# A change to a kernel

A Trainium2 kernel in raw Bass for eight cores. Each change is traced through the code before it is run; then its result is given, and at the end why.

## The inputs

From the reference program:

~~~python
kernel_name = 'mk_seq_preln_d1_jaxref_4096_1a0668'
def setup_inputs(seed: int = 0):
    np.random.seed(seed)
    _w = jnp.asarray
    def _L0_attn_setup():
        import jax, jax.numpy as jnp
        import numpy as np
        H = 4096
        D = H // 4
        key = jax.random.key(seed)
        k1, k2, k3, k4, k5 = jax.random.split(key, 5)
        x = jax.random.normal(k1, (4, 4096, H), dtype=jnp.float32)
        s_in = 1.0 / np.sqrt(H)
        Wqkv = jax.random.normal(k2, (H, 3 * D), dtype=jnp.float32) * s_in
        bqkv = jax.random.normal(k3, (3 * D,), dtype=jnp.float32) * 0.01
        Wo = jax.random.normal(k4, (D, H), dtype=jnp.float32) * (1.0 / np.sqrt(D))
        bo = jax.random.normal(k5, (H,), dtype=jnp.float32) * 0.01
        return {'x': x, 'Wqkv': Wqkv, 'bqkv': bqkv, 'Wo': Wo, 'bo': bo}
    _L0_attn_in = _L0_attn_setup()
    def _L0_ffn_setup():
        import jax, jax.numpy as jnp
        import numpy as np
        GROUP = 128
        def dequant(q, scales, zeros):
            out_dim, in_dim = q.shape
            g = in_dim // GROUP
            w = (q.astype(jnp.float32).reshape(out_dim, g, GROUP) - zeros[:, :, None]) * scales[:, :, None]
            return w.reshape(out_dim, in_dim)
        key = jax.random.key(seed)
        ks = jax.random.split(key, 10)
        H, I = (4096, 11008)
        B, S = (64, 1)
        inp = {'x': jax.random.normal(ks[0], (B, S, H), dtype=jnp.float32), 'gate_qweight': jax.random.randint(ks[1], (I, H), 0, 16, dtype=jnp.int32), 'gate_scales': jax.random.uniform(ks[2], (I, H // GROUP), dtype=jnp.float32) * 0.02, 'gate_zeros': jax.random.uniform(ks[3], (I, H // GROUP), dtype=jnp.float32) * 16.0, 'up_qweight': jax.random.randint(ks[4], (I, H), 0, 16, dtype=jnp.int32), 'up_scales': jax.random.uniform(ks[5], (I, H // GROUP), dtype=jnp.float32) * 0.02, 'up_zeros': jax.random.uniform(ks[6], (I, H // GROUP), dtype=jnp.float32) * 16.0, 'down_qweight': jax.random.randint(ks[7], (H, I), 0, 16, dtype=jnp.int32), 'down_scales': jax.random.uniform(ks[8], (H, I // GROUP), dtype=jnp.float32) * 0.02, 'down_zeros': jax.random.uniform(ks[9], (H, I // GROUP), dtype=jnp.float32) * 16.0}
        return inp
    _L0_ffn_in = _L0_ffn_setup()
    _d = {
        "L0_attn_x": _L0_attn_in["x"],
        "L0_attn_Wqkv": _L0_attn_in["Wqkv"],
        "L0_attn_bqkv": _L0_attn_in["bqkv"],
        "L0_attn_Wo": _L0_attn_in["Wo"],
        "L0_attn_bo": _L0_attn_in["bo"],
        "L0_ffn_gate_qweight": _L0_ffn_in["gate_qweight"],
        "L0_ffn_gate_scales": _L0_ffn_in["gate_scales"],
        "L0_ffn_gate_zeros": _L0_ffn_in["gate_zeros"],
        "L0_ffn_up_qweight": _L0_ffn_in["up_qweight"],
        "L0_ffn_up_scales": _L0_ffn_in["up_scales"],
        "L0_ffn_up_zeros": _L0_ffn_in["up_zeros"],
        "L0_ffn_down_qweight": _L0_ffn_in["down_qweight"],
        "L0_ffn_down_scales": _L0_ffn_in["down_scales"],
        "L0_ffn_down_zeros": _L0_ffn_in["down_zeros"],
    }
    _x0 = _d["L0_attn_x"]
    _d["L0_attn_x"] = jax.random.normal(jax.random.fold_in(jax.random.key(seed), 1), (4, 2048, 4096), dtype=_x0.dtype)
    del _x0
    return _d
~~~

## The kernel

This version passes the check below. Parts that the changes do not touch are left out, as marked.

~~~python
import contextlib
import numpy as np
import ml_dtypes
import concourse.bass as bass
import concourse.mybir as mybir
from concourse.bass_utils import run_bass_kernel_spmd
F32 = mybir.dt.float32
BF16 = mybir.dt.bfloat16
U16 = mybir.dt.uint16
AF = mybir.ActivationFunctionType
ALU = mybir.AluOpType
AX = mybir.AxisListType
H = 4096
S = 2048
TOK = 1024
D = 1024
FI = 11008
NHC = H // 128
NDC = D // 128
NIC = FI // 128
EPS = 1e-5
QSCALE = 1.0 / 32.0
IKINDS = ((0, 64, 0, 2), (64, 16, 64, 8), (80, 4, 80, 32), (84, 2, 84, 64))
NM = NIC
NPR = NM // 2
U_A11, U_A12, U_A22, U_S1, U_S3, U_S2, U_S4 = range(7)
# ... lines 27 to 39 stand in the diff
    if (_jo, KCH[_ci][2]) not in DSZ:
        DSZ.append((_jo, KCH[_ci][2]))
DSZ_LAST = [max(x for x, (jo, ci) in enumerate(DST) if (jo, KCH[ci][2]) == s) for s in DSZ]
# ... lines 43 to 47 left out
def build_nc():
# ... lines 49 to 63 left out
    d_y = dram("y", [128, NHC, TOK], F32, "ExternalOutput")
    d_ha = dram("ha_scr", [128, NIC, TOK], BF16, "Internal")
    with contextlib.ExitStack() as ctx:
        def sem(name):
            return ctx.enter_context(nc.semaphore(name))
        def sems(name, n):
            return [sem(f"{name}{i}") for i in range(n)]
# ... lines 71 to 79 left out
        s_bo = const("bo_sb", 32, F32, 4)
# ... lines 81 to 86 left out
        s_grp = const("grp_sb", 128, BF16, 2)
        s_msk = const("msk_sb", 2, F32, 4)
        org = 18048
        def at(name, kib, cols, dt):
            return nc.alloc_sbuf_tensor_at(name, [128, cols], dt, offset=org + int(kib * 1024))
        s_x = [at("x0", 16, 32 * 512, BF16), at("x1", 148, 32 * 512, BF16),
               at("x2", 64, 32 * 512, BF16), at("x3", 96, 32 * 512, BF16)]
# ... lines 94 to 104 left out
        s_o = [at(f"o{i}", 180 + 2 * i, D, BF16) for i in range(2)]
        s_wo = at("wo_bf", 64, NHC * NDC * 128, BF16)
        s_xo = [at(f"xo{i}", 16 + 2 * i, 512, F32) for i in range(4)]
# ... lines 108 to 125 stand in the diff
        s_sz = [at(f"sz{i}", 176 + 2 * i, 512, F32) for i in range(2)]
        s_bf = at("b_f", 180, 256, F32)
        s_bh = at("b_h", 181, 256, BF16)
        s_bw = [at(f"b_w{i}", 181.5 + 0.5 * i, 256, BF16) for i in range(2)]
        s_xg1, s_xg2, s_xgd = (at(n, 182.5 + i, 512, BF16) for i, n in enumerate(("xg1", "xg2", "xgd")))
# ... lines 131 to 133 left out
        s_sg11, s_sg12, s_sg21, s_sg22 = (at(f"sg{i}", 193.5 + 2 * i, 512, F32) for i in range(4))
        s_hao = at("hao", 201.5, 2 * TOK, BF16)
        s_ha = at("ha", 0, NIC * TOK, BF16)
# ... lines 137 to 141 left out
        bk = [ctx.enter_context(nc.psum_tensor(f"bank{i}", [128, 512], F32)) for i in range(8)]
        ld_id, ld_grp, ld_bias, v_cst, a_bq = sem("ld_id"), sem("ld_grp"), sem("ld_bias"), sem("v_cst"), sem("a_bq")
        ld_x = [sems(f"ld_x{c}_", 4) for c in range(4)]
        ld_w, t_vu = sems("ld_w", 3), sem("t_vu")
        v_sq, t_s, a_ln, v_ln, v_nm, v_xn = (sem("v_sq"), sem("t_s"), sem("a_ln"), sem("v_ln"),
                                             sem("v_nm"), sem("v_xn"))
        t_qk, a_qk, t_v, a_v = sem("t_qk"), sem("a_qk"), sem("t_v"), sem("a_v")
        t_sc, v_mx, v_nmx, a_x, v_rs, v_ri = (sem("t_sc"), sem("v_mx"), sem("v_nmx"), sem("a_x"),
                                              sem("v_rs"), sem("v_ri"))
# ... lines 151 to 158 stand in the diff
        ld_ha, ld_dsz, ld_dst = sems("ld_ha", 11), sems("ld_dsz", 6), sems("ld_dst", 3)
# ... lines 160 to 170 stand in the diff
        def prog_sync(e):
            e.dma_start(out=s_id[:], in_=d_id).then_inc(ld_id, 16)
            e.dma_start(out=s_grp[:], in_=d_grp).then_inc(ld_grp, 16)
            e.dma_start(out=s_msk[:], in_=d_msk).then_inc(ld_grp, 16)
            def load_weights(m):
                if m >= 2:
                    e.wait_ge(v_b, 3 * (m - 2) + 1)
# ... lines 178 to 184 stand in the diff
                if n >= 4:
# ... lines 186 to 213 stand in the diff
                z = DSZ.index((jo, kind))
                if x == min(y for y, (j2, c2) in enumerate(DST) if j2 == jo and KCH[c2][2] == kind):
# ... lines 216 to 219 left out
                if x == 1:
                    e.wait_ge(t_p, T_ALL)
# ... lines 222 to 225 left out
        def prog_vector(e):
# ... lines 227 to 291 left out
            def deq(m, tile, half, out):
                e.scalar_tensor_tensor(
                    out=out[:].rearrange("p (k o) -> p k o", k=16),
                    in0=s_stg[tile][:, half * 2048:(half + 1) * 2048].rearrange("p (k o) -> p k o", k=16),
                    scalar=8.0,
                    in1=s_sz[m % 2][:, tile * 128:(tile + 1) * 128].unsqueeze(1).to_broadcast([128, 16, 128]),
                    op0=ALU.subtract, op1=ALU.mult).then_inc(v_w, 1)
            def slot_free(m, u):
                if last_reader(m, u) > 0:
                    e.wait_ge(t_p, last_reader(m, u))
            def make_a11(m):
# ... lines 303 to 334 stand in the diff
                    e.wait_ge(v_b, 3 * m)
                e.scalar_tensor_tensor(out=s_bf[:], in0=s_sz[m % 2][:, 256:512], scalar=8.0,
                                       in1=s_sz[m % 2][:, 0:256], op0=ALU.subtract, op1=ALU.mult).then_inc(v_b, 1)
                e.wait_ge(v_b, 3 * m + 1)
# ... lines 339 to 357 stand in the diff
                e.scalar_tensor_tensor(out=s_t2[t][:], in0=s2[:], scalar=1.0 / H, in1=s_t2[t][:],
                                       op0=ALU.mult, op1=ALU.subtract).then_inc(v_l2, 1)
                e.wait_ge(a_l2, 2 * t + 2)
                e.reciprocal(out=s_rs2[t][:], in_=s_t2[t][:]).then_inc(v_l2, 1)
                e.wait_ge(v_l2, 3 * t + 2)
                e.scalar_tensor_tensor(out=s_mr2[t][:], in0=s1[:], scalar=1.0 / H, in1=s_rs2[t][:],
                                       op0=ALU.mult, op1=ALU.mult).then_inc(v_l2, 1)
                e.wait_ge(v_l2, 3 * t + 3)
            e.wait_ge(v_ot, 8)
            for n in range(2 * NHC):
# ... lines 368 to 377 stand in the diff
                    make_a11(0)
                if n == 8:
                    make_a12(0)
                if n == 10:
                    make_a21(0)
# ... lines 383 to 457 stand in the diff
                if pr >= 1 and a == 1:
# ... lines 459 to 471 stand in the diff
                if m + 1 < NM:
                    make_a11(m + 1)
                    make_a12(m + 1)
                    make_a21(m + 1)
# ... lines 476 to 482 stand in the diff
                    make_s3(m + 1)
# ... lines 484 to 490 stand in the diff
                if m % 2 == 1:
                    e.wait_ge(t_p, pos("a5", m))
                    gated(m // 2, 1, bk[3], s_sg12, 3)
            def down_sub(x):
                jo, ci = DST[x]
                b, n, kind = KCH[ci]
# ... lines 497 to 501 left out
                e.tensor_tensor(
                    out=s_dtm[x % 2][:, 0:n * 128].rearrange("p (k o) -> p k o", k=n),
                    in0=s_dst[x % 3][:, 0:n * 128].rearrange("p (k o) -> p k o", k=n),
                    in1=s_dsz[z % 6][:, 128:256].unsqueeze(1).to_broadcast([128, n, 128]),
                    op=ALU.subtract).then_inc(v_ds, 1)
            def down_mul(x):
                jo, ci = DST[x]
# ... lines 509 to 524 left out
        def prog_scalar(e):
# ... lines 526 to 575 left out
            def exps(qt):
# ... lines 577 to 579 left out
                for kc in range(4):
                    e.activation(out=s_p[qt % 2][:, kc * 512:(kc + 1) * 512], in_=bk[kc][:], func=AF.Exp,
                                 bias=s_nm[:, qt:qt + 1], scale=1.0,
                                 accum_out=s_sum[:, 4 * qt + kc: 4 * qt + kc + 1]).then_inc(a_x, 1)
            exps(0)
            for qt in range(8):
# ... lines 586 to 588 left out
                e.activation(out=s_pt[qt % 2][:, 0:1024], in_=bk[4][:].bitcast(BF16), func=AF.Identity,
                             bias=0.0, scale=1.0).then_inc(a_t, 1)
# ... lines 591 to 595 left out
                for dh in range(2):
                    e.wait_ge(t_pv, 2 * qt + dh + 1)
                    e.activation(out=s_o[qt % 2][:, dh * 512:(dh + 1) * 512], in_=bk[6 + dh][:],
                                 func=AF.Identity, bias=0.0, scale=s_ri[:, qt:qt + 1]).then_inc(a_o, 1)
            def ln2_root(t):
                e.wait_ge(t_st, 2 * NHC * (t + 1))
                e.wait_ge(t_d, NHC * (t + 1))
                e.activation(out=s_t2[t][:], in_=bk[4 + t][:], func=AF.Square, bias=0.0,
                             scale=1.0 / H).then_inc(a_l2, 1)
                e.wait_ge(v_l2, 3 * t + 1)
                e.activation(out=s_t2[t][:], in_=s_t2[t][:], func=AF.Sqrt, bias=s_eps[:, 0:1],
                             scale=1.0).then_inc(a_l2, 1)
            for n in range(2 * NHC):
# ... lines 609 to 640 stand in the diff
            def silu(pr, sg, gate, a):
# ... lines 642 to 663 stand in the diff
            for jo in range(NHC):
                e.wait_ge(t_dc, DST.index((jo, 11)) + 1)
                for t in range(2):
# ... lines 667 to 669 left out
                    e.activation(out=s_acc[n % 2][:], in_=dbank(jo, t)[:], func=AF.Identity, bias=0.0,
                                 scale=1.0).then_inc(a_y, 1)
        def prog_tensor(e):
# ... lines 673 to 685 left out
            def qk_group(w, t):
# ... lines 687 to 693 left out
                for j in range(NHC):
                    if w in (0, 24):
                        e.wait_ge(v_xn, c * NHC + j + 1)
                    last = e.matmul(out=bk[(w % 2) * 2 + t][:], lhsT=s_w[w % 3][:, j * 128:(j + 1) * 128],
# ... lines 698 to 818 left out
            for n in range(2 * NHC):
# ... lines 820 to 824 left out
                for dc in range(NDC):
                    last = e.matmul(out=bk[n % 4][:],
# ... lines 827 to 829 left out
                last.then_inc(t_d, 1)
                if n >= 2:
# ... lines 832 to 845 stand in the diff
                                    rhs=b[:, j * 512:(j + 1) * 512], start=(start and j == 0), stop=(j == 15),
                                    skip_group_check=not start)
                return last
# ... lines 849 to 916 stand in the diff
                a4(m)
                if m + 1 < NM:
                    a0(m + 1)
                a5(m)
                c6(m)
            for x, (jo, ci) in enumerate(DST):
# ... lines 923 to 936 stand in the diff
            e.dma_start(out=s_bo[:], in_=d_bo).then_inc(ld_bias, 16)
            def load_x(c, i):
# ... lines 939 to 977 left out
            for jg in range(8):
                e.dma_start(out=s_wo[:, jg * 4096:(jg + 1) * 4096], in_=d_wo[jg]).then_inc(ld_wo[jg], 16)
# ... lines 980 to 986 stand in the diff
                            in_=s_hao[:].rearrange("p (k t) -> p k t", k=2)).then_inc(st_ha, 16)
            def load_ha(i):
                n = min(8, NIC - 8 * i)
                e.dma_start(out=s_ha[:, 8 * i * TOK:(8 * i + n) * TOK].rearrange("p (k t) -> p k t", k=n),
                            in_=d_ha[:, 8 * i:8 * i + n, :]).then_inc(ld_ha[i], 16)
# ... lines 992 to 1008 stand in the diff
                            accum_op=ALU.add).then_inc(st_y[n % 2], 16)
            for i in range(2):
# ... lines 1011 to 1108 left out
~~~

## The check

Each version is built for the chip and then run in the instruction-level simulator with its race detector on. The run must end, and the outputs must be finite and agree with the reference within bounds. A version can fail by a data race, a semaphore race, a deadlock, NaN or inf, wrong values, a read of memory that it has not written, or a refusal by the build. The simulator fills memory that was never written with NaN and refuses most reads of bytes that still belong to an earlier tile. The race detector takes semaphore waits and drains, with what follows from them, as order. Queue order serves between TensorE's matmuls and transposes, except in the row-tile case below; on another engine it does not order a compute instruction's write after an earlier compute instruction's read, whatever the distance. It also counts as data races, when nothing orders them, two engines on one PSUM bank and 32-partition quadrant, reads included; two matmuls from different row tiles of one tiling mode into one bank and quadrant; and two Pool instructions in which different Q7 cores both read or both write the same 16 partitions, the cores being counted from each operand's start partition. A wait on an engine's compute instruction covers its earlier compute instructions. Most reads of SBUF or PSUM bytes last written under another tensor's name are refused, padding included.

## Change 1, to the kernel above

~~~diff
--- before.py
+++ after.py
@@ -27,13 +27,16 @@
 NSLOT = 11
 def pos(k, m):
     if m == 0:
-        return {"a0": 1, "b1": 2, "c3": 3, "a2": 4, "a4": 5, "a5": 7, "c6": 8}[k]
+        return {"c11": 2, "c21": 3, "c12": 6, "c22": 7}[k]
+    if m == 1:
+        return {"a0": 1, "b1": 4, "a2": 5, "c3": 8, "a4": 9, "a5": 11, "c6": 12}[k]
     if k == "a0":
-        return 7 * m - 1
-    n = 7 * m + {"c3": 2, "a2": 3, "b1": 4, "a4": 5, "a5": 7, "c6": 8}[k]
+        return 7 * m - 4
+    n = 7 * m + {"c3": -1, "a2": 0, "b1": 1, "a4": 2, "a5": 4, "c6": 5}[k]
     return n - 1 if m == NM - 1 and k in ("a5", "c6") else n
+NORD = (7, 6, 5, 4, 3, 2, 1, 0)
 READER = {U_A11: "a0", U_A12: "b1", U_A22: "c6", U_S1: "a4", U_S3: "c3", U_S2: "a2", U_S4: "a5"}
-KCH = [(b, 8, 0) for b in range(0, 64, 8)] + [(64, 8, 1), (72, 8, 1), (80, 4, 2), (84, 2, 3)]
+KCH = [(8 * i, 8, 0) for i in (0, 1, 6, 3, 4, 2, 5, 7)] + [(64, 8, 1), (72, 8, 1), (80, 4, 2), (84, 2, 3)]
 DST = [(jo, ci) for ci in range(12) for jo in range(4)] + [(jo, ci) for jo in range(4, NHC) for ci in range(12)]
 DSZ = []
 for _jo, _ci in DST:
@@ -108,18 +111,17 @@
         s_r1c = [at(f"r1c{i}", 24 + 2 * i, 512, F32) for i in range(4)]
         s_r1b = [at(f"r1b{i}", 201.5 + i, 512, BF16) for i in range(4)]
         s_r1q = [at(f"r1q{i}", 189.5 + i, 512, BF16) for i in range(4)]
-        s_rr = [at(f"rr{i}", 193.5 + 2 * i, 512, F32) for i in range(4)]
-        s_t2 = [at("l2t0", 32, 512, F32), at("l2t1", 96, 512, F32)]
-        s_rs2 = [at("l2r0", 34, 512, F32), at("l2r1", 98, 512, F32)]
-        s_mr2 = [at("l2m0", 36, 512, F32), at("l2m1", 100, 512, F32)]
+        s_rr = [at(f"rr{i}", 193.5 + 4 * i, 1024, F32) for i in range(2)]
+        s_r1h = at("r1h", 64, NHC * 512, F32)
+        s_t2 = [at("l2t0", 32, 512, F32), at("l2t1", 189.5, 512, F32)]
+        s_rs2 = [at("l2r0", 34, 512, F32), at("l2r1", 191.5, 512, F32)]
+        s_mr2 = [at("l2m0", 36, 512, F32), at("l2m1", 193.5, 512, F32)]
         s_xh1 = at("xg_hi1", 201.5, 512, BF16)
         s_xf1 = at("xg_f1", 202.5, 512, F32)
         s_xh2 = at("xg_hi2", 204.5, 512, BF16)
-        s_xfd = at("xg_fd", 193.5, 512, F32)
-        s_xhd = at("xg_hid", 195.5, 512, BF16)
-        s_b11, s_t3, s_b12, s_b21, s_t1, s_b22, s_t4 = (at(n, 16 * i, 16 * 512, BF16) for i, n in enumerate(
-            ("b11", "t3", "b12", "b21", "t1", "b22", "t4")))
-        s_tt2 = at("t2", 32, 16 * 512, BF16)
+        s_b11, s_t3, s_b22, s_b21, s_t1, s_t4, s_b12 = (at(n, 16 * i, 16 * 512, BF16) for i, n in enumerate(
+            ("b11", "t3", "b22", "b21", "t1", "t4", "b12")))
+        s_tt2 = at("t2", 96, 16 * 512, BF16)
         s_wsl = [at(f"wsl{i}", 112 + 4 * i, 2048, BF16) for i in range(NSLOT)]
         s_a21 = at("a21", 156, 2048, BF16)
         s_stg = [at("stg0", 160, 4096, U16), at("stg1", 168, 4096, U16)]
@@ -151,8 +153,9 @@
         t_t, a_t, v_t, t_pv, a_o, t_ot, v_ot = (sem("t_t"), sem("a_t"), sem("v_t"), sem("t_pv"),
                                                 sem("a_o"), sem("t_ot"), sem("v_ot"))
         ld_wo, ld_xo, t_d, v_r1, st_r1 = sems("ld_wo", 8), sems("ld_xo", 4), sem("t_d"), sem("v_r1"), sems("st_r1", 4)
+        st_h, t_n2 = sems("st_h", 8), sem("t_n2")
         a_rb, t_st, a_l2, v_l2 = sem("a_rb"), sem("t_st"), sem("a_l2"), sem("v_l2")
-        ld_rr, v_m2, v_n2 = sems("ld_rr", 4), sem("v_m2"), sem("v_n2")
+        ld_rr, v_m2, v_n2 = sems("ld_rr", 2), sem("v_m2"), sem("v_n2")
         ld_stg, ld_sz, v_w, v_b, t_p = sems("ld_stg", 2), sems("ld_sz", 2), sem("v_w"), sem("v_b"), sem("t_p")
         a_s, v_c, a_g, v_h, st_ha = sem("a_s"), sem("v_c"), sem("a_g"), sem("v_h"), sem("st_ha")
         v_t2, t_xg, a_xg, v_xg = sem("v_t2"), sem("t_xg"), sem("a_xg"), sem("v_xg")
@@ -160,11 +163,15 @@
         v_ds, v_dd, t_dc, a_y = sem("v_ds"), sem("v_dd"), sem("t_dc"), sem("a_y")
         st_y = sems("st_y", 2)
         def wslot(m, u):
-            return s_wsl[(7 * m + u + 4) % NSLOT]
+            return s_wsl[((u if m == 0 else 7 * m - 3 + u) + 4) % NSLOT]
         def last_reader(m, u):
+            if m == 2 and u < 4:
+                return pos("c22", 0)
             if u >= 4:
-                return pos(READER[u - 4], m - 1) if m >= 1 else 0
-            return pos(READER[u + 3], m - 2) if m >= 2 else 0
+                return pos(READER[u - 4], m - 1) if m >= 2 else 0
+            return pos(READER[u + 3], m - 2) if m >= 3 else 0
+        def w_done(m, k):
+            return k if m == 0 else 8 * m - 4 + k
         T_ALL = pos("c6", NM - 1)
         def dbank(jo, t):
             return bk[((6, 7), (0, 1), (2, 4), (3, 5))[jo % 4][t]]
@@ -178,7 +185,7 @@
                 e.dma_start(out=s_sz[m % 2][:], in_=d_gusz[m // 2, m % 2]).then_inc(ld_sz[m % 2], 16)
                 for i in range(2):
                     if m >= 1:
-                        e.wait_ge(v_w, 8 * (m - 1) + (2 if i == 0 else 4))
+                        e.wait_ge(v_w, w_done(m - 1, 2 if i == 0 else 4))
                     e.dma_start(out=s_stg[i][:], in_=d_gu[2 * (m // 2) + i, m % 2]).then_inc(ld_stg[i], 16)
             def load_xo(n):
                 t, j = n // NHC, n % NHC
@@ -186,28 +193,28 @@
                     e.wait_ge(v_r1, n - 3)
                 e.dma_start(out=s_xo[n % 4][:],
                             in_=d_x[t, j // 8, :, (j % 8) * 512:(j % 8 + 1) * 512]).then_inc(ld_xo[n % 4], 16)
-            def load_rr(m):
-                t, j = m // NHC, m % NHC
-                e.wait_ge(st_r1[m % 4], 16 * (m // 4 + 1))
-                if m >= 4:
-                    e.wait_ge(v_n2, m - 3)
-                e.dma_start(out=s_rr[m % 4][:],
-                            in_=d_y[:, j, t * 512:(t + 1) * 512]).then_inc(ld_rr[m % 4], 16)
+            def load_rr(k):
+                for m in (2 * k, 2 * k + 1):
+                    e.wait_ge(st_r1[m % 4], 16 * (m // 4 + 1))
+                if k >= 2:
+                    e.wait_ge(v_n2, k - 1)
+                e.dma_start(out=s_rr[k % 2][:].rearrange("p (k t) -> p k t", k=2),
+                            in_=d_y[:, 2 * k:2 * k + 2, 0:512]).then_inc(ld_rr[k % 2], 16)
             e.wait_ge(t_pv, 16)
             for n in range(4):
                 load_xo(n)
             load_weights(0)
             for n in range(4, 2 * NHC):
                 load_xo(n)
-                if n == 24:
+                if n == 15:
                     load_weights(1)
-                if n >= 36:
-                    load_rr(n - 36)
-            for m in range(28, 2 * NHC):
-                load_rr(m)
+                if n >= 37 and n % 2 == 1:
+                    load_rr((n - 37) // 2)
+            load_rr(14)
+            load_rr(15)
             for m in range(2, NM):
                 load_weights(m)
-            e.wait_ge(v_w, 8 * (NM - 1) + 4)
+            e.wait_ge(v_w, w_done(NM - 1, 4))
             e.wait_ge(v_b, 3 * NM)
             for x, (jo, ci) in enumerate(DST):
                 b, n, kind = KCH[ci]
@@ -303,32 +310,32 @@
                 e.wait_ge(ld_sz[m % 2], 16 * (m // 2 + 1))
                 e.wait_ge(ld_stg[0], 16 * (m + 1))
                 slot_free(m, U_A11)
-                if m >= 1:
-                    e.wait_ge(v_w, 8 * m)
+                if m >= 2:
+                    e.wait_ge(v_w, w_done(m - 1, 8))
                 deq(m, 0, 0, wslot(m, U_A11))
             def make_a12(m):
                 slot_free(m, U_A12)
                 deq(m, 0, 1, wslot(m, U_A12))
             def make_a21(m):
                 e.wait_ge(ld_stg[1], 16 * (m + 1))
-                deq(m, 1, 0, s_a21)
+                deq(m, 1, 0, s_a21 if m else wslot(0, 2))
             def make_a22(m):
                 slot_free(m, U_A22)
-                deq(m, 1, 1, wslot(m, U_A22))
+                deq(m, 1, 1, wslot(m, U_A22) if m else wslot(0, 3))
             def make_s1(m):
                 slot_free(m, U_S1)
-                e.wait_ge(v_w, 8 * m + 4)
+                e.wait_ge(v_w, w_done(m, 4))
                 e.tensor_add(out=wslot(m, U_S1)[:], in0=s_a21[:], in1=wslot(m, U_A22)[:]).then_inc(v_w, 1)
             def make_s3(m):
                 slot_free(m, U_S3)
                 e.tensor_sub(out=wslot(m, U_S3)[:], in0=wslot(m, U_A11)[:], in1=s_a21[:]).then_inc(v_w, 1)
             def make_s2(m):
                 slot_free(m, U_S2)
-                e.wait_ge(v_w, 8 * m + 5)
+                e.wait_ge(v_w, w_done(m, 5))
                 e.tensor_sub(out=wslot(m, U_S2)[:], in0=wslot(m, U_S1)[:], in1=wslot(m, U_A11)[:]).then_inc(v_w, 1)
             def make_s4(m):
                 slot_free(m, U_S4)
-                e.wait_ge(v_w, 8 * m + 7)
+                e.wait_ge(v_w, w_done(m, 7))
                 e.tensor_sub(out=wslot(m, U_S4)[:], in0=wslot(m, U_A12)[:], in1=wslot(m, U_S2)[:]).then_inc(v_w, 1)
             def make_b(m):
                 if m >= 1:
@@ -339,19 +346,35 @@
                 e.tensor_copy(out=s_bh[:], in_=s_bf[:]).then_inc(v_b, 1)
                 e.wait_ge(v_b, 3 * m + 2)
                 if m >= 2:
-                    e.wait_ge(t_p, pos("c6", m - 2))
+                    e.wait_ge(t_p, pos("c6" if m >= 3 else "c22", m - 2))
                 e.scalar_tensor_tensor(out=s_bw[m % 2][:], in0=s_bh[:], scalar=s_msk[:, 0:1], in1=s_bf[:],
                                        op0=ALU.mult, op1=ALU.add).then_inc(v_b, 1)
-            def norm_mul(m):
-                e.wait_ge(ld_rr[m % 4], 16 * (m // 4 + 1))
-                rr = s_rr[m % 4][:]
-                e.tensor_mul(out=rr, in0=rr, in1=s_rs2[m // NHC][:]).then_inc(v_m2, 1)
-            def norm_sub(m):
-                t, j = m // NHC, m % NHC
-                e.wait_ge(v_m2, m + 1)
-                xn = ((s_b11, s_b21), (s_b12, s_b22))[t][j // 16]
-                e.tensor_sub(out=xn[:, (j % 16) * 512:(j % 16 + 1) * 512], in0=s_rr[m % 4][:],
-                             in1=s_mr2[t][:]).then_inc(v_n2, 1)
+            def norm_mul(k):
+                e.wait_ge(ld_rr[k % 2], 16 * (k // 2 + 1))
+                rr = s_rr[k % 2][:].rearrange("p (k t) -> p k t", k=2)
+                e.tensor_tensor(out=rr, in0=rr, in1=s_rs2[0][:].unsqueeze(1).to_broadcast([128, 2, 512]),
+                                op=ALU.mult).then_inc(v_m2, 1)
+            def norm_sub(k):
+                e.wait_ge(v_m2, k + 1)
+                xn = (s_b11, s_b21)[k // 8][:, (k % 8) * 1024:(k % 8 + 1) * 1024]
+                e.tensor_tensor(out=xn.rearrange("p (k t) -> p k t", k=2),
+                                in0=s_rr[k % 2][:].rearrange("p (k t) -> p k t", k=2),
+                                in1=s_mr2[0][:].unsqueeze(1).to_broadcast([128, 2, 512]),
+                                op=ALU.subtract).then_inc(v_n2, 1)
+            def norm4_mul(i):
+                c = NORD[i]
+                e.wait_ge(st_h[c], 64)
+                rr = s_r1h[:, c * 2048:(c + 1) * 2048].rearrange("p (k t) -> p k t", k=4)
+                e.tensor_tensor(out=rr, in0=rr, in1=s_rs2[1][:].unsqueeze(1).to_broadcast([128, 4, 512]),
+                                op=ALU.mult).then_inc(v_m2, 1)
+            def norm4_sub(i):
+                c = NORD[i]
+                e.wait_ge(v_m2, 16 + i + 1)
+                xn = (s_b12, s_b22)[c // 4][:, (c % 4) * 2048:(c % 4 + 1) * 2048]
+                e.tensor_tensor(out=xn.rearrange("p (k t) -> p k t", k=4),
+                                in0=s_r1h[:, c * 2048:(c + 1) * 2048].rearrange("p (k t) -> p k t", k=4),
+                                in1=s_mr2[1][:].unsqueeze(1).to_broadcast([128, 4, 512]),
+                                op=ALU.subtract).then_inc(v_n2, 1)
             def ln2_stats(t):
                 s1, s2 = bk[4 + t], bk[6 + t]
                 e.wait_ge(a_l2, 2 * t + 1)
@@ -368,10 +391,11 @@
                 j = n % NHC
                 e.wait_ge(t_d, n + 1)
                 e.wait_ge(ld_xo[n % 4], 16 * (n // 4 + 1))
-                if n >= 4:
+                if 4 <= n < NHC:
                     e.wait_ge(st_r1[n % 4], 16 * (n // 4))
                     e.wait_ge(a_rb, 2 * (n - 4) + 2)
-                e.scalar_tensor_tensor(out=s_r1c[n % 4][:], in0=bk[n % 4][:], scalar=s_bo[:, j:j + 1],
+                r1 = s_r1c[n % 4][:] if n < NHC else s_r1h[:, j * 512:(j + 1) * 512]
+                e.scalar_tensor_tensor(out=r1, in0=bk[n % 4][:], scalar=s_bo[:, j:j + 1],
                                        in1=s_xo[n % 4][:], op0=ALU.add, op1=ALU.add).then_inc(v_r1, 1)
                 if n == 6:
                     e.wait_ge(ld_grp, 32)
@@ -383,75 +407,88 @@
                 if n == 12:
                     make_a22(0)
                 if n == 14:
-                    make_s1(0)
-                if n == 16:
-                    make_s3(0)
-                if n == 18:
-                    make_s2(0)
+                    make_b(0)
+                if n == 17:
+                    make_a11(1)
                 if n == 20:
-                    make_s4(0)
-                if n == 22:
-                    make_b(0)
+                    make_a12(1)
+                if n == 23:
+                    make_a21(1)
+                if n == 26:
+                    make_a22(1)
+                if n == 29:
+                    make_b(1)
                 if n == 35:
                     ln2_stats(0)
-                if n >= 36:
-                    norm_mul(n - 36)
-                    if n >= 37:
-                        norm_sub(n - 37)
-            for m in range(28, NHC):
-                norm_mul(m)
-                norm_sub(m - 1)
-            norm_sub(NHC - 1)
+                if n >= 37 and n % 2 == 1:
+                    norm_mul((n - 37) // 2)
+                if n >= 38 and n % 2 == 0:
+                    norm_sub((n - 38) // 2)
+            norm_sub(13)
+            for k in (14, 15):
+                norm_mul(k)
+                norm_sub(k)
+            e.wait_ge(v_n2, 16)
             ln2_stats(1)
-            e.wait_ge(v_n2, NHC)
-            for m in range(NHC, 2 * NHC):
-                norm_mul(m)
-                if m > NHC:
-                    norm_sub(m - 1)
-                if m == NHC + 12:
-                    e.wait_ge(a_xg, 2)
-                    e.scalar_tensor_tensor(out=s_xg1[:], in0=s_xh1[:], scalar=s_msk[:, 1:2], in1=bk[6][:],
-                                           op0=ALU.mult, op1=ALU.add).then_inc(v_xg, 1)
-            norm_sub(2 * NHC - 1)
+            e.wait_ge(a_rb, 4 * NHC)
             for i in range(4):
-                e.wait_ge(st_r1[i], 16 * 16)
-            e.wait_ge(a_rb, 4 * NHC)
-            e.wait_ge(v_n2, 2 * NHC)
-            for i in range(2):
-                w = slice(i * 4096, (i + 1) * 4096)
-                e.tensor_sub(out=s_t3[:, w], in0=s_b22[:, w], in1=s_b12[:, w]).then_inc(v_t2, 1)
-            for i in range(2):
-                w = slice(i * 4096, (i + 1) * 4096)
-                e.tensor_sub(out=s_t1[:, w], in0=s_b12[:, w], in1=s_b11[:, w]).then_inc(v_t2, 1)
+                norm4_mul(i)
+                if i >= 1:
+                    norm4_sub(i - 1)
+            norm4_sub(3)
+            e.wait_ge(v_n2, 20)
+            make_s1(1)
+            make_s3(1)
+            make_s2(1)
+            make_s4(1)
+            e.wait_ge(a_xg, 2)
+            e.scalar_tensor_tensor(out=s_xg1[:], in0=s_xh1[:], scalar=s_msk[:, 1:2], in1=bk[4][:],
+                                   op0=ALU.mult, op1=ALU.add).then_inc(v_xg, 1)
+            for i in range(4):
+                e.wait_ge(st_r1[i], 16 * 8)
+            def sub4(out, in0, in1, c):
+                w = slice(c * 2048, (c + 1) * 2048)
+                e.tensor_sub(out=out[:, w], in0=in0[:, w], in1=in1[:, w]).then_inc(v_t2, 1)
+            for i in range(4, 8):
+                norm4_mul(i)
+                norm4_sub(i)
+                e.wait_ge(v_n2, 16 + i + 1)
+                if i == 7:
+                    for c in (3, 2, 1, 0):
+                        sub4(s_t1, s_b12, s_b11, c)
+                sub4(s_t3, s_b22, s_b12, NORD[i])
+            e.wait_ge(v_t2, 8)
+            for c in (3, 2, 1, 0):
+                if c > 0:
+                    e.wait_ge(t_n2, 8 - c)
+                else:
+                    e.wait_ge(t_xg, 2)
+                sub4(s_tt2, s_b22, s_t1, c)
             e.wait_ge(a_xg, 3)
-            e.scalar_tensor_tensor(out=s_xg2[:], in0=s_xh2[:], scalar=s_msk[:, 1:2], in1=bk[7][:],
+            e.scalar_tensor_tensor(out=s_xg2[:], in0=s_xh2[:], scalar=s_msk[:, 1:2], in1=bk[2][:],
                                    op0=ALU.mult, op1=ALU.add).then_inc(v_xg, 1)
-            e.tensor_tensor(out=s_xfd[:], in0=s_xf1[:], in1=bk[7][:], op=ALU.subtract).then_inc(v_xg, 1)
-            e.wait_ge(v_t2, 4)
-            for i in range(2):
-                w = slice(i * 4096, (i + 1) * 4096)
-                e.tensor_sub(out=s_tt2[:, w], in0=s_b22[:, w], in1=s_t1[:, w]).then_inc(v_t2, 1)
+            e.wait_ge(v_xg, 1)
+            e.tensor_tensor(out=s_xf1[:], in0=s_xf1[:], in1=bk[2][:], op=ALU.subtract).then_inc(v_xg, 1)
+            e.wait_ge(v_t2, 12)
             e.wait_ge(v_xg, 3)
-            e.tensor_copy(out=s_xhd[:], in_=s_xfd[:]).then_inc(v_xg, 1)
-            e.wait_ge(v_t2, 6)
-            for i in range(2):
-                w = slice(i * 4096, (i + 1) * 4096)
-                e.tensor_sub(out=s_t4[:, w], in0=s_b21[:, w], in1=s_tt2[:, w]).then_inc(v_t2, 1)
+            e.tensor_copy(out=s_xh1[:], in_=s_xf1[:]).then_inc(v_xg, 1)
+            for c in (3, 2, 1, 0):
+                sub4(s_t4, s_b21, s_tt2, c)
             e.wait_ge(v_xg, 4)
-            e.scalar_tensor_tensor(out=s_xgd[:], in0=s_xhd[:], scalar=s_msk[:, 1:2], in1=s_xfd[:],
+            e.scalar_tensor_tensor(out=s_xgd[:], in0=s_xh1[:], scalar=s_msk[:, 1:2], in1=s_xf1[:],
                                    op0=ALU.mult, op1=ALU.add).then_inc(v_xg, 1)
             def add_c11(m):
                 e.wait_ge(t_p, pos("b1", m))
-                e.wait_ge(a_s, 3 * m + 1)
+                e.wait_ge(a_s, 3 * m - 2)
                 e.tensor_tensor(out=s_s1[m % 2][:], in0=bk[3 * (m % 2) + 1][:], in1=s_s1[m % 2][:],
                                 op=ALU.add).then_inc(v_c, 1)
             def add_c22(m):
                 e.wait_ge(t_p, pos("c3", m))
-                e.wait_ge(a_s, 3 * m + 3)
+                e.wait_ge(a_s, 3 * m)
                 e.tensor_tensor(out=s_s4[:], in0=bk[3 * (m % 2) + 2][:], in1=s_s4[:], op=ALU.add).then_inc(v_c, 1)
             def add_c21(m):
                 e.wait_ge(t_p, pos("c6", m))
-                e.wait_ge(a_s, 3 * m + 2)
+                e.wait_ge(a_s, 3 * m - 1)
                 e.tensor_tensor(out=s_s2[:], in0=bk[3 * (m % 2) + 2][:], in1=s_s2[:], op=ALU.add).then_inc(v_c, 1)
             def gated(pr, i, up, sg, a):
                 e.wait_ge(a_g, 4 * pr + a)
@@ -459,13 +496,13 @@
                     e.wait_ge(st_ha, 16 * pr)
                 e.tensor_tensor(out=s_hao[:, i * 512:(i + 1) * 512], in0=up[:], in1=sg[:],
                                 op=ALU.mult).then_inc(v_h, 1)
-            for m in range(NM + 1):
-                if 1 <= m < NM:
+            for m in range(1, NM + 1):
+                if 2 <= m < NM:
                     make_s4(m)
-                if m >= 1:
+                if m >= 2:
                     add_c21(m - 1)
                     if m % 2 == 0:
-                        e.wait_ge(v_c, 3 * m)
+                        e.wait_ge(v_c, 3 * (m - 1))
                         gated((m - 1) // 2, 2, s_s2, s_sg21, 4)
                 if m == NM:
                     break
@@ -476,7 +513,7 @@
                     make_a22(m + 1)
                 add_c11(m)
                 if m % 2 == 1:
-                    e.wait_ge(v_c, 3 * m + 1)
+                    e.wait_ge(v_c, 3 * m - 2)
                     gated(m // 2, 0, s_s1[1], s_sg11, 1)
                 if m + 1 < NM:
                     make_s1(m + 1)
@@ -484,7 +521,7 @@
                     make_s2(m + 1)
                 add_c22(m)
                 if m % 2 == 1:
-                    e.wait_ge(v_c, 3 * m + 2)
+                    e.wait_ge(v_c, 3 * m - 1)
                     gated(m // 2, 3, s_s4, s_sg22, 2)
                 if m + 1 < NM:
                     make_b(m + 1)
@@ -609,32 +646,33 @@
                 e.wait_ge(v_r1, n + 1)
                 if n >= 4:
                     e.wait_ge(t_st, 2 * (n - 4) + 2)
-                e.activation(out=s_r1b[n % 4][:], in_=s_r1c[n % 4][:], func=AF.Identity, bias=0.0,
+                r1 = s_r1c[n % 4][:] if n < NHC else s_r1h[:, (n - NHC) * 512:(n - NHC + 1) * 512]
+                e.activation(out=s_r1b[n % 4][:], in_=r1, func=AF.Identity, bias=0.0,
                              scale=1.0).then_inc(a_rb, 1)
-                e.activation(out=s_r1q[n % 4][:], in_=s_r1c[n % 4][:], func=AF.Square, bias=0.0,
+                e.activation(out=s_r1q[n % 4][:], in_=r1, func=AF.Square, bias=0.0,
                              scale=1.0).then_inc(a_rb, 1)
                 if n == 34:
                     ln2_root(0)
             ln2_root(1)
             e.wait_ge(t_xg, 1)
-            e.activation(out=s_xh1[:], in_=bk[6][:], func=AF.Identity, bias=0.0, scale=1.0).then_inc(a_xg, 1)
-            e.activation(out=s_xf1[:], in_=bk[6][:], func=AF.Identity, bias=0.0, scale=1.0).then_inc(a_xg, 1)
+            e.activation(out=s_xh1[:], in_=bk[4][:], func=AF.Identity, bias=0.0, scale=1.0).then_inc(a_xg, 1)
+            e.activation(out=s_xf1[:], in_=bk[4][:], func=AF.Identity, bias=0.0, scale=1.0).then_inc(a_xg, 1)
             def hold_s1(m):
                 pr = m // 2
                 e.wait_ge(t_p, pos("a0", m))
-                if m >= 2:
+                if m >= 3:
                     e.wait_ge(a_g if m % 2 == 0 else v_h, 4 * (pr - 1) + 1)
                 e.activation(out=s_s1[m % 2][:], in_=bk[3 * (m % 2)][:], func=AF.Identity, bias=0.0,
                              scale=1.0).then_inc(a_s, 1)
             def hold_s2(m):
                 e.wait_ge(t_p, pos("a2", m))
-                if m >= 1:
+                if m >= 2:
                     e.wait_ge(a_g if m % 2 == 1 else v_h, 4 * ((m - 1) // 2) + 4)
                 e.activation(out=s_s2[:], in_=bk[3 * (m % 2)][:], func=AF.Identity, bias=0.0,
                              scale=1.0).then_inc(a_s, 1)
             def hold_s4(m):
                 e.wait_ge(t_p, pos("a4", m))
-                if m >= 1:
+                if m >= 2:
                     e.wait_ge(a_g if m % 2 == 1 else v_h, 4 * ((m - 1) // 2) + 2)
                 e.activation(out=s_s4[:], in_=bk[3 * (m % 2)][:], func=AF.Identity, bias=0.0,
                              scale=1.0).then_inc(a_s, 1)
@@ -642,22 +680,30 @@
                 if pr >= 1:
                     e.wait_ge(v_h, 4 * (pr - 1) + a)
                 e.activation(out=sg[:], in_=gate[:], func=AF.Silu, bias=0.0, scale=1.0).then_inc(a_g, 1)
-            hold_s1(0)
+            hold_s1(1)
             e.wait_ge(t_xg, 2)
-            e.activation(out=s_xh2[:], in_=bk[7][:], func=AF.Identity, bias=0.0, scale=1.0).then_inc(a_xg, 1)
-            for m in range(NM):
+            e.activation(out=s_xh2[:], in_=bk[2][:], func=AF.Identity, bias=0.0, scale=1.0).then_inc(a_xg, 1)
+            hold_s2(1)
+            e.wait_ge(t_p, pos("c22", 0))
+            silu(0, s_sg11, bk[0], 1)
+            silu(0, s_sg22, bk[7], 2)
+            silu(0, s_sg12, bk[6], 3)
+            silu(0, s_sg21, bk[1], 4)
+            hold_s4(1)
+            hold_s1(2)
+            for m in range(2, NM):
                 if m % 2 == 1:
-                    e.wait_ge(v_c, 3 * m)
+                    e.wait_ge(v_c, 3 * (m - 1))
                     silu(m // 2, s_sg21, s_s2, 4)
                 hold_s2(m)
                 hold_s4(m)
                 if m % 2 == 0:
-                    e.wait_ge(v_c, 3 * m + 1)
+                    e.wait_ge(v_c, 3 * m - 2)
                     silu(m // 2, s_sg11, s_s1[0], 1)
                 if m + 1 < NM:
                     hold_s1(m + 1)
                 if m % 2 == 0:
-                    e.wait_ge(v_c, 3 * m + 2)
+                    e.wait_ge(v_c, 3 * m - 1)
                     silu(m // 2, s_sg22, s_s4, 2)
                     e.wait_ge(t_p, pos("a5", m))
                     silu(m // 2, s_sg12, bk[0], 3)
@@ -832,14 +878,6 @@
                     ln2_sums(n - 2)
             ln2_sums(2 * NHC - 2)
             ln2_sums(2 * NHC - 1)
-            def group_sums(t, b1, b2, bank):
-                for j in range(NHC):
-                    if t == 1:
-                        e.wait_ge(v_n2, NHC + j + 1)
-                    x = (b1, b2)[j // 16]
-                    last = e.matmul(out=bank[:], lhsT=s_grp[:], rhs=x[:, (j % 16) * 512:(j % 16 + 1) * 512],
-                                    start=(j == 0), stop=(j == NHC - 1))
-                last.then_inc(t_xg, 1)
             def product(bank, m, u, b, start):
                 for j in range(16):
                     last = e.matmul(out=bank[:], lhsT=wslot(m, u)[:, j * 128:(j + 1) * 128],
@@ -849,68 +887,107 @@
             def zeros(bank, m, tile, xg):
                 return e.matmul(out=bank[:], lhsT=s_bw[m % 2][:, tile * 128:(tile + 1) * 128], rhs=xg[:],
                                 start=False, stop=True, skip_group_check=True)
-            def read_by(m, a):
-                e.wait_ge(a_g if m % 2 == 0 else v_h, 4 * (m // 2 - 1) + a)
             def a0(m):
-                e.wait_ge(v_w, 8 * m + 1)
+                e.wait_ge(v_w, w_done(m, 1))
                 if m >= 2:
-                    read_by(m, 3)
+                    e.wait_ge(a_g if m % 2 == 0 else v_h, 4 * (m // 2 - 1) + 3)
                 product(bk[3 * (m % 2)], m, U_A11, s_b11, True).then_inc(t_p, 1)
             def b1(m):
-                e.wait_ge(v_w, 8 * m + 2)
+                e.wait_ge(v_w, w_done(m, 2))
                 e.wait_ge(v_b, 3 * m + 3)
-                if m >= 2:
-                    e.wait_ge(v_c, 3 * (m - 2) + 1)
+                if m == 2:
+                    e.wait_ge(a_g, 4)
+                elif m >= 3:
+                    e.wait_ge(v_c, 3 * (m - 2) - 2)
                 product(bk[3 * (m % 2) + 1], m, U_A12, s_b21, True)
-                if m == 0:
-                    e.wait_ge(v_xg, 1)
                 zeros(bk[3 * (m % 2) + 1], m, 0, s_xg1).then_inc(t_p, 1)
             def c3(m):
-                e.wait_ge(v_w, 8 * m + 6)
+                e.wait_ge(v_w, w_done(m, 6))
                 e.wait_ge(v_b, 3 * m + 3)
-                if m >= 2:
-                    e.wait_ge(v_c, 3 * (m - 2) + 3)
+                if m == 2:
+                    e.wait_ge(v_xg, 3)
+                else:
+                    e.wait_ge(v_c, 3 * (m - 2))
                 product(bk[3 * (m % 2) + 2], m, U_S3, s_t3, True)
-                if m == 0:
-                    e.wait_ge(v_xg, 2)
                 zeros(bk[3 * (m % 2) + 2], m, 1, s_xg2).then_inc(t_p, 1)
             def a2(m):
-                e.wait_ge(v_w, 8 * m + 7)
-                e.wait_ge(a_s, 3 * m + 1)
+                e.wait_ge(v_w, w_done(m, 7))
+                e.wait_ge(a_s, 3 * m - 2)
                 product(bk[3 * (m % 2)], m, U_S2, s_tt2, False).then_inc(t_p, 1)
             def a4(m):
-                e.wait_ge(a_s, 3 * m + 2)
+                e.wait_ge(a_s, 3 * m - 1)
                 product(bk[3 * (m % 2)], m, U_S1, s_t1, False).then_inc(t_p, 1)
             def a5(m):
-                e.wait_ge(v_w, 8 * m + 8)
-                e.wait_ge(a_s, 3 * m + 3)
+                e.wait_ge(v_w, w_done(m, 8))
+                e.wait_ge(a_s, 3 * m)
                 product(bk[3 * (m % 2)], m, U_S4, s_b22, False)
                 zeros(bk[3 * (m % 2)], m, 0, s_xg2).then_inc(t_p, 1)
             def c6(m):
-                e.wait_ge(v_c, 3 * m + 2)
+                e.wait_ge(v_c, 3 * m - 1)
                 product(bk[3 * (m % 2) + 2], m, U_A22, s_t4, False)
-                if m == 0:
+                if m == 1:
                     e.wait_ge(v_xg, 5)
                 zeros(bk[3 * (m % 2) + 2], m, 1, s_xgd).then_inc(t_p, 1)
-            e.wait_ge(v_n2, NHC)
+            def plain(bank, tile, x1, x2, blocks, first, last):
+                for j in blocks:
+                    w = wslot(0, 2 * tile + j // 16)
+                    x = (x1, x2)[j // 16]
+                    e.matmul(out=bank[:], lhsT=w[:, (j % 16) * 128:(j % 16 + 1) * 128],
+                             rhs=x[:, (j % 16) * 512:(j % 16 + 1) * 512], start=(j == first), stop=False)
+            def group_sum(bank, x1, x2, blocks, first, last):
+                for j in blocks:
+                    x = (x1, x2)[j // 16]
+                    mm = e.matmul(out=bank[:], lhsT=s_grp[:], rhs=x[:, (j % 16) * 512:(j % 16 + 1) * 512],
+                                  start=(j == first), stop=(j == last))
+                return mm
+            e.wait_ge(v_n2, 16)
             e.wait_ge(v_l2, 3)
             e.wait_ge(ld_grp, 32)
-            group_sums(0, s_b11, s_b21, bk[6])
+            group_sum(bk[4], s_b11, s_b21, range(NHC), 0, NHC - 1).then_inc(t_xg, 1)
+            e.wait_ge(v_w, 4)
             e.wait_ge(v_r1, 2 * NHC)
-            a0(0)
+            plain(bk[0], 0, s_b11, s_b21, range(NHC), 0, None)
+            plain(bk[1], 1, s_b11, s_b21, range(NHC), 0, None)
+            a0(1)
+            e.wait_ge(v_xg, 1)
+            e.wait_ge(v_b, 3)
+            e.matmul(out=bk[0][:], lhsT=s_bw[0][:, 0:128], rhs=s_xg1[:], start=False, stop=True).then_inc(t_p, 1)
+            e.matmul(out=bk[1][:], lhsT=s_bw[0][:, 128:256], rhs=s_xg1[:], start=False, stop=True).then_inc(t_p, 1)
+            b1(1)
             e.wait_ge(v_l2, 6)
-            group_sums(1, s_b12, s_b22, bk[7])
-            b1(0)
-            e.wait_ge(v_t2, 2)
-            c3(0)
-            e.wait_ge(v_t2, 6)
-            a2(0)
-            a4(0)
-            a0(1)
-            a5(0)
-            e.wait_ge(v_t2, 8)
-            c6(0)
-            for m in range(1, NM):
+            for i in range(8):
+                e.wait_ge(v_n2, 16 + i + 1)
+                blocks = range(4 * NORD[i], 4 * NORD[i] + 4)
+                plain(bk[6], 0, s_b12, s_b22, blocks, 4 * NORD[0], None)
+                plain(bk[7], 1, s_b12, s_b22, blocks, 4 * NORD[0], None)
+                mm = group_sum(bk[2], s_b12, s_b22, blocks, 4 * NORD[0], 4 * NORD[7] + 3)
+                mm.then_inc(t_n2 if i < 7 else t_xg, 1)
+            e.wait_ge(v_w, w_done(1, 8))
+            for i in range(4):
+                e.wait_ge(v_t2, (1, 2, 3, 8)[i])
+                c = 3 - i
+                for j in range(4 * c, 4 * c + 4):
+                    e.matmul(out=bk[5][:], lhsT=wslot(1, U_S3)[:, j * 128:(j + 1) * 128],
+                             rhs=s_t3[:, j * 512:(j + 1) * 512], start=(j == 12), stop=False)
+            e.wait_ge(a_s, 1)
+            for i in range(4):
+                e.wait_ge(v_t2, 9 + i)
+                c = 3 - i
+                for j in range(4 * c, 4 * c + 4):
+                    last = e.matmul(out=bk[3][:], lhsT=wslot(1, U_S2)[:, j * 128:(j + 1) * 128],
+                                    rhs=s_tt2[:, j * 512:(j + 1) * 512], start=False, stop=(j == 3),
+                                    skip_group_check=True)
+            last.then_inc(t_p, 1)
+            e.wait_ge(v_xg, 2)
+            e.matmul(out=bk[6][:], lhsT=s_bw[0][:, 0:128], rhs=s_xg2[:], start=False, stop=True).then_inc(t_p, 1)
+            e.matmul(out=bk[7][:], lhsT=s_bw[0][:, 128:256], rhs=s_xg2[:], start=False, stop=True).then_inc(t_p, 1)
+            e.matmul(out=bk[5][:], lhsT=s_bw[1][:, 128:256], rhs=s_xg2[:], start=False, stop=True).then_inc(t_p, 1)
+            a4(1)
+            a0(2)
+            a5(1)
+            e.wait_ge(v_t2, 16)
+            c6(1)
+            for m in range(2, NM):
                 c3(m)
                 a2(m)
                 b1(m)
@@ -923,14 +1000,14 @@
                 b, n, kind = KCH[ci]
                 e.wait_ge(v_dd, x + 1)
                 if jo == 0:
-                    e.wait_ge(ld_ha[ci if ci < 11 else 10], 16)
+                    e.wait_ge(ld_ha[b // 8], 16)
                 if jo >= 4 and ci == 0:
                     e.wait_ge(a_y, 2 * (jo - 4) + 2)
                 for t in range(2):
                     for kk in range(n):
                         last = e.matmul(out=dbank(jo, t)[:], lhsT=s_dwt[x % 4][:, kk * 128:(kk + 1) * 128],
                                         rhs=s_ha[:, (b + kk) * TOK + t * 512:(b + kk) * TOK + (t + 1) * 512],
-                                        start=(b + kk == 0), stop=(b + kk == NIC - 1))
+                                        start=(ci == 0 and kk == 0), stop=(b + kk == NIC - 1))
                 last.then_inc(t_dc, 1)
         def prog_gpsimd(e):
             e.dma_start(out=s_bqkv[:], in_=d_bqkv).then_inc(ld_bias, 16)
@@ -980,7 +1057,11 @@
             for n in range(2 * NHC):
                 t, j = n // NHC, n % NHC
                 e.wait_ge(v_r1, n + 1)
-                e.dma_start(out=d_y[:, j, t * 512:(t + 1) * 512], in_=s_r1c[n % 4][:]).then_inc(st_r1[n % 4], 16)
+                if t == 0:
+                    e.dma_start(out=d_y[:, j, 0:512], in_=s_r1c[n % 4][:]).then_inc(st_r1[n % 4], 16)
+                else:
+                    e.dma_start(out=d_y[:, j, 512:1024],
+                                in_=s_r1h[:, j * 512:(j + 1) * 512]).then_inc(st_h[j // 4], 16)
             def store_ha(pr):
                 e.wait_ge(v_h, 4 * pr + 4)
                 e.dma_start(out=d_ha[:, 2 * pr:2 * pr + 2, :],
@@ -992,17 +1073,19 @@
             for pr in range(NPR - 1):
                 store_ha(pr)
             e.wait_ge(st_ha, 16 * (NPR - 1))
-            for i, k in enumerate(("a0", "c3", "a2", "b1")):
+            for i, k in ((0, "a0"), (1, "c3"), (6, "a2"), (3, "b1")):
                 e.wait_ge(t_p, pos(k, NM - 1))
                 load_ha(i)
             store_ha(NPR - 1)
-            for i in range(4, 11):
-                e.wait_ge(t_dc, 4 * (i - 4) + 1)
+            for n, i in enumerate((4, 2, 5, 7, 8, 9, 10)):
+                e.wait_ge(t_dc, 4 * n + 1)
                 if i == 10:
                     e.wait_ge(st_ha, 16 * NPR)
                 load_ha(i)
             for i in range(4):
-                e.wait_ge(st_r1[i], 16 * 16)
+                e.wait_ge(st_r1[i], 16 * 8)
+            for c in range(8):
+                e.wait_ge(st_h[c], 64)
             for n in range(2 * NHC):
                 e.wait_ge(a_y, n + 1)
                 e.dma_start(out=d_y[:, n // 2, (n % 2) * 512:(n % 2 + 1) * 512], in_=s_acc[n % 2][:],
~~~

### Trace

Step 1. Hunks in order.
- `pos`, `NORD`, `KCH`: new `t_p` numbering; unit 0 leaves the seven-product scheme; down chunks reordered.
- Tiles: `s_rr` becomes two 4 KiB tiles, `s_r1h` is 64 KiB at 64, `l2t1/l2r1/l2m1` move to 189.5 to 195.5, `s_xfd/s_xhd` go, operand tiles are permuted, `t2` moves to 96.
- Semaphores: `st_h` (8), `t_n2`; `ld_rr` shrinks to 2.
- `wslot`, `last_reader`, `w_done`: unit 0 makes four weight tiles.
- Sync: paired `load_rr`, `load_weights(1)` at n=15.
- Vector: makers, paired norms, quarter norms, chunked subs, new `xg` chain, shifted `v_c` counts.
- Scalar: `r1h` source, xg sums from banks 4 and 2, four silus straight from PSUM, unit loop from 2.
- Tensor: `plain`, `group_sum`, chunked c3 and a2 for m=1, new waits.
- Gpsimd: split stores; `load_ha` order 0,1,6,3,4,2,5,7 to 10.

Step 2. Does `pos` match the PE increments? Issue order: a0(1)=1, bank 0 bias=2, bank 1 bias=3, b1(1)=4, a2(1)=5, bank 6=6, bank 7=7, bank 5=8, a4(1)=9, a0(2)=10, a5(1)=11, c6(1)=12. The table gives these, with a0(2)=7*2-4=10. For m=2: c3=13, a2=14, b1=15, a4=16, a0(3)=17, a5=18, c6=19. At m=85 there is no a0(86), so a5 and c6 drop by one, as coded.

Step 3. Slots. Unit 0 uses 4 to 7. Unit 1 uses A11=8, A12=9, A22=10, S1 to S4=0 to 3. Unit 2 uses 4 to 7, then 8, 9, 10. For u<4 at m=2 the wait is `pos("c22", 0)`=7, after every `plain`. S3(2) overwrites A11(1), which Vector itself read in `make_s2(1)`; queue order would not serve, but `make_a11(2)` waits `w_done(1, 8)`=12, covering it and the `s_a21` reads. `v_w` runs 4 for unit 0 and 5 to 12 for unit 1, matching 8m-4+k.

Step 4. `s_r1h` spans 64 to 128, exactly over `s_wo`, still being read for n≥32. Is live weight overwritten? Block j of `r1h` is 2 KiB at 64+2j; a `wo` block is 1024 bf16 = 2 KiB, and each load of 4096 columns carries four of them. The write at n=32+j follows `e.wait_ge(t_d, n + 1)`, the last use of block j. The lhsT slice itself is left out; the load layout supports j order.

Step 5. Later overlaps with `r1h`. Chunks are 8 KiB. S1 to S4(1), at 112 to 128, cover chunks 6 and 7, consumed at i=0,1; `e.wait_ge(v_n2, 20)` precedes. `b12` at 96 to 112 covers chunks 4 and 5, consumed at i=2,3, same wait. Stores are drained by `st_h[c]`≥64 before each in-place multiply (four stores, full count); Scalar's reads by `a_rb`≥4*NHC. `t1` over chunks 0,1 follows `v_n2`≥24; `t4` over chunks 2,3 likewise. `b22` at 32 to 48 covers `l2t0/r0/m0`, whose readers end at `v_n2` 16. `t3` at 16 to 32 covers `xo` and `r1c`; `st_r1`≥128 (8 stores each) and `a_rb` close both.

Step 6. `tt2` shares 96 to 112 with `b12`. Chunk c=3 waits `t_n2`≥5, posted after i=4, whose NORD entry is 3; c=2 takes 6, c=1 takes 7, c=0 takes `t_xg`≥2. The posting matmul is the last reader of that chunk. Vector's own reads of `b12` close with `v_t2`≥8.

Step 7. Small tiles. `l2t1` and `l2r1` lie over `r1q`; Scalar waits for all `t_st` first. `l2m1` lies over `rr0`, after `v_n2`≥16. sg11 overlays `l2m1`; silu waits `t_p`≥7, behind PE's `v_n2`≥24. hao overlays xh1, xf1; the first gated write waits `v_c`≥1, a Vector instruction after the last `xgd` read. The positions of `s_s1`, `s_s2`, `s_s4` are left out; 8 KiB between 185.5 and 193.5 remains for them. `s_s2` and `s_s4` are written after `t_p` 5 and 9, past `v_n2` 24; `s_s1[1]` is written earlier, so its unseen place matters.

Step 8. PSUM. Bank 4: `group_sum` waits `v_l2`≥3, ending the stats reads; b1(1) writes it after `v_xg`≥1, which follows `a_xg`≥2. Banks 0 to 3 wait `v_r1`≥64. Banks 5, 6, 7 wait `v_l2`≥6. Bank 2 is read by Scalar then Vector (`a_xg`≥3), and c3(2) waits `v_xg`≥3, covering both readers. Bank 0: a0(2) waits `a_g`≥3, above silu 1. Bank 1: b1(2) waits `a_g`≥4. Bank 3: a2 waits `a_s`≥1, a4 waits 2, a5 waits 3, a0(3) waits `v_h`≥3. The PSUM page guards by bank and quadrant; every reader pair is covered by a semaphore.

Step 9. Accumulation flags: the first `plain` block is j=28 for banks 6 and 7, start there; bank 2 starts at 28 and stops at 3; bank 5 starts at j=12, the first issued; a2 continues bank 3 with start False. Only one starting group is open in a bank at a time, so no `first_mm` clears another open group's bits.

Step 10. Chunk counts. `v_t2`: t3 chunks 3, 2, 1 give 1, 2, 3; four t1 chunks give 4 to 7; t3 chunk 0 gives 8; tt2 9 to 12; t4 13 to 16. PE waits (1,2,3,8), 9+i and 16 agree. `v_xg`: xg1, xg2, difference, copy, xgd = 1 to 5; the in-place waits agree.

Step 11. Is there a cycle? Vector needs `a_xg` 2; Scalar gets it from `t_xg` 1 after `ln2_root(1)`, fed by `ln2_stats(1)` earlier on Vector. PE's `v_xg` 1 then follows. Vector's `t_xg` 2 needs only `v_n2` 24. xg2 needs Scalar's xh2, behind `hold_s1(1)` (`t_p` 1). `make_a11(2)` needs `t_p` 7, whose `v_xg` 2 comes earlier on Vector. Then a0(2) gets `v_w` 13. `hold_s2(2)` needs `v_h` 4, reached after c6(1), which needs `v_c` 2. No cycle. Sync: `load_rr(k)` at n=37+2k needs `v_n2` k-1, posted at Vector n=34+2k, already loaded. `load_weights(1)` needs `v_w` 4, at n=12.

Step 12. Counts `a_s` 3m-2, 3m-1, 3m and `v_c` likewise start at m=1, as issued. `gated` pairs a_g 1 to 4 with sg11, sg22, sg12, sg21 from banks 0, 7, 6, 1: C11, C22, C12, C21, correct.

Step 13. Down phase. Regions 0, 1, 6, 3 hold b11, t3, t2, b21, freed by a0, c3, a2, b1. The others wait `t_dc`, behind `T_ALL`. The sequence matches KCH; `ld_ha[b // 8]` maps 80 and 84 to 10; start is on ci=0. How weight packing indexes KCH is left out.

Step 14. Nothing printed fails. The riskiest access is `r1h` written over live `s_wo`, closed by `e.wait_ge(t_d, n + 1)`; next is tt2 over `b12`, closed by `e.wait_ge(t_n2, 8 - c)` for c > 0 and `e.wait_ge(t_xg, 2)` for c=0. The residual doubt lies in unseen tile positions and packing. The forecast is a pass.

Verdict before the run: it passes the check (chance of passing: 82 in 100).

### Result

The version passed the check. It also gave the right result on a Trainium2 chip.

## Why change 1 passed

A near version deadlocked:

~~~text
DeadlockException: Deadlock detected!
simulate(): machine quiescent with 5 timeline(s) still parked — deadlock:
  Core 0: DVE is stuck at I-3155 (EventSemaphore, just before kernel.py:451): t_n2 (Sem174) is 7 and must be >= 8. Everything found on this core that adds to it has run; PE I-16708 (Matmult, kernel.py:937) is the last in program order.
  Core 0: ACT is stuck at I-10180 (EventSemaphore, just before kernel.py:668): t_p (Sem189) is 4 and must be >= 5. PE I-16763 (Matmult, kernel.py:974) would add 1, but comes 4 instructions after I-16759, where PE is stuck; 594 more instructions would add to it.
[cut]
~~~

From that version to this one:

~~~diff
--- before.py
+++ after.py
@@ -460,5 +460,8 @@
             e.wait_ge(v_t2, 8)
             for c in (3, 2, 1, 0):
-                e.wait_ge(t_n2, 8 - c)
+                if c > 0:
+                    e.wait_ge(t_n2, 8 - c)
+                else:
+                    e.wait_ge(t_xg, 2)
                 sub4(s_tt2, s_b22, s_t1, c)
             e.wait_ge(a_xg, 3)
~~~

`s_tt2` and `s_b12` now share offset 96, so Vector may overwrite a `b12` chunk only after TensorE's last read of it. TensorE posts one count per chunk: `mm.then_inc(t_n2 if i < 7 else t_xg, 1)`. So `t_n2` ends at 7, and the eighth post, after chunk 0, goes to `t_xg`. Vector waits `t_n2` for 5, 6, 7 on chunks 3, 2, 1, then `e.wait_ge(t_xg, 2)` for chunk 0; `t_xg` 1 came from the bank 4 sum. The posting matmul is the last reader in TensorE order, and a wait on it covers the earlier ones. Vector's own `b12` reads end at `v_t2` 8.

The near version waited `8 - c` for c=0 as well. Its message, `t_n2 (Sem174) is 7 and must be >= 8`, is that count. TensorE then likely parks at the last `e.wait_ge(v_t2, 9 + i)`, needing 12: the message puts the next `t_p` post 4 instructions after it, the four matmuls of one chunk. Scalar, at `t_p` 4 of 5, likely waits in `hold_s2(1)` for that post.

The deciding rule comes from code and message: a wait must not exceed the increments its semaphore can receive.

The trace in hindsight. The forecast was right. Step 6 decided it: it took "c=0 takes `t_xg`≥2" and placed the post for c=3 after i=4, whose NORD entry is 3. Step 11 denied a cycle without stating that `t_n2` stops at 7, though step 6 had already used the right waits. Steps 4, 7 and 13 rested on left-out lines: the `s_wo` slice, the places of `s_s1`, `s_s2` and `s_s4`, and the weight packing. The pass settles these for the simulator, and the chip gave the right result in its own run.

To carry over. When a loop's last post goes to a different semaphore, count the posts each semaphore receives and check every wait on it, the last trip included, against that total.
